# A change to a kernel

A Trainium2 kernel in raw Bass. Each change is traced through the code before it is run; then its result is given, and at the end why.

## The inputs

From the reference program:

~~~python
kernel_name = 'mk_gnn_resnorm_d1_gnn_r32_e8a216'
_drawn_inputs = setup_inputs
def setup_inputs(seed: int=0):
    np.random.seed(seed)
    _w = jnp.asarray
    def _rec_inputs():
        import jax
        import jax.numpy as jnp
        _gk = jax.random.key(seed)
        x = -0.0005121 + 1.001 * jax.random.normal(jax.random.fold_in(_gk, 1), (3125, 64), jnp.float32)
        _s = jax.random.randint(jax.random.fold_in(_gk, 2), (25000,), 0, 3125, jnp.int32)
        _d = jax.random.randint(jax.random.fold_in(_gk, 3), (25000,), 0, 3125, jnp.int32)
        _loop = jnp.arange(3125, dtype=jnp.int32)
        src = jnp.concatenate([_s, _d, _loop])
        dst = jnp.concatenate([_d, _s, _loop])
        _o = jnp.argsort(dst, stable=True)
        src = src[_o]
        dst = dst[_o]
        edge_weight1 = jax.random.uniform(jax.random.fold_in(_gk, 12), (53125, 1), jnp.float32, 0.0, 0.999999)
        return (x, src, dst, edge_weight1)
    x, src, dst, edge_weight1 = _rec_inputs()
    def _L0_gnn_setup():
        import jax, jax.numpy as jnp
        import numpy as np
        N_NODES = 50000
        N_EDGES = 25000
        NODE_NF = 64
        HIDDEN_NF = 128
        def _linear_params(key, fan_in, fan_out):
            kw, kb = jax.random.split(key)
            bound = 1.0 / np.sqrt(fan_in)
            W = jax.random.uniform(kw, (fan_in, fan_out), minval=-bound, maxval=bound, dtype=jnp.float32)
            b = jax.random.uniform(kb, (fan_out,), minval=-bound, maxval=bound, dtype=jnp.float32)
            return (W, b)
        key = jax.random.key(seed)
        ks = jax.random.split(key, 8)
        h = jax.random.normal(ks[0], (N_NODES, NODE_NF), dtype=jnp.float32)
        row = jax.random.randint(ks[1], (N_EDGES,), 0, N_NODES)
        col = jax.random.randint(ks[2], (N_EDGES,), 0, N_NODES)
        dist = jax.random.uniform(ks[3], (N_EDGES, 1), dtype=jnp.float32)
        eW1, eb1 = _linear_params(ks[4], 2 * NODE_NF + 1, HIDDEN_NF)
        eW2, eb2 = _linear_params(ks[5], HIDDEN_NF, HIDDEN_NF)
        nW1, nb1 = _linear_params(ks[6], HIDDEN_NF + NODE_NF, HIDDEN_NF)
        nW2, nb2 = _linear_params(ks[7], HIDDEN_NF, NODE_NF)
        return {'h': h, 'row': row, 'col': col, 'dist': dist, 'eW1': eW1, 'eb1': eb1, 'eW2': eW2, 'eb2': eb2, 'nW1': nW1, 'nb1': nb1, 'nW2': nW2, 'nb2': nb2}
    _L0_gnn_all = _L0_gnn_setup()
    _L0_gnn_in = {k: v for k, v in _L0_gnn_all.items() if k in ('eW1', 'eb1', 'eW2', 'eb2', 'nW1', 'nb1', 'nW2', 'nb2')}
    del _L0_gnn_all
    return {'x': x, 'src': src, 'dst': dst, 'edge_weight1': edge_weight1, 'L0_gnn_eW1': _L0_gnn_in['eW1'], 'L0_gnn_eb1': _L0_gnn_in['eb1'], 'L0_gnn_eW2': _L0_gnn_in['eW2'], 'L0_gnn_eb2': _L0_gnn_in['eb2'], 'L0_gnn_nW1': _L0_gnn_in['nW1'], 'L0_gnn_nb1': _L0_gnn_in['nb1'], 'L0_gnn_nW2': _L0_gnn_in['nW2'], 'L0_gnn_nb2': _L0_gnn_in['nb2']}
def setup_inputs(seed=0):
    import zlib
    import numpy as np
    out = dict(_drawn_inputs(seed))
    spreads = {}
    factors = {'edge_weight1': 39.441, 'L0_gnn_nb1': 4.257}
    for name, (base, spread) in spreads.items():
        noise = np.random.default_rng([zlib.crc32(name.encode()), seed]).standard_normal(out[name].shape)
        drawn = base * np.exp(spread * noise) if base else spread * noise
        out[name] = jnp.asarray(drawn.astype(out[name].dtype))
    for name, factor in factors.items():
        out[name] = (out[name] * factor).astype(out[name].dtype)
    return out
~~~

## The kernel

This version passes the check below. Parts that the changes do not touch are left out, as marked.

~~~python
from contextlib import ExitStack
import concourse.bass as bass
from concourse import mybir
F32 = mybir.dt.float32
BF16 = mybir.dt.bfloat16
I32 = mybir.dt.int32
ALU = mybir.AluOpType
ACT = mybir.ActivationFunctionType
AX = mybir.AxisListType
ENG = mybir.EngineType
NODES, NF, HID = 3125, 64, 128
EDGES = 53125
LO = 125
WIN = NODES // LO
EP = 125
ECOL = EDGES // EP
SLOT = 128
GT = 4
SPLITS = 3
EPS = 1e-5
ROUND = 1.5 * 2.0 ** 23
LOAD = [50, 30, 40, 42, 54, 52, 52, 52, 53]
CHUNKS = len(LOAD)
COL0 = [sum(LOAD[:k]) for k in range(CHUNKS)]
EVEN = [n + n % 2 for n in LOAD]
# ... lines 26 to 33 left out
TILES = FLUSH + WIN
GROUPS = TILES // GT
TABLE = 512
CMAX, NMAX, BATCH = max(COLS), max(EVEN), 6
V = 4
MERGED = 4
HALF = WIN // 2 + 1
WSPLIT = [(0, HALF), (HALF, WIN)]
RING = 6
# ... lines 43 to 48 stand in the diff
assert all(EP * COL0[k] // SLOT + FULL[k] <= TABLE for k in range(CHUNKS)) and EP * max(LOAD) + SLOT <= 8000
def chunk_of(g):
    for k in range(CHUNKS):
        if GT * (g + 1) <= SURE[k]:
# ... lines 53 to 137 left out
FLUSH_GROUP = FLUSH // GT
TIGHT = FLUSH_GROUP - 4
# ... lines 140 to 157 left out
def build(nc, x, src, dst, edge_weight, eW1, eb1, eW2, eb2, nW1, nb1, nW2, nb2, out):
    with ExitStack() as ctx:
        def sb(name, shape, dt=F32):
            return ctx.enter_context(nc.sbuf_tensor(name, shape, dt))
        def ps(name, shape, dt=F32):
            return ctx.enter_context(nc.psum_tensor(name, shape, dt))
# ... lines 164 to 170 left out
        iota0_b = sb("iota0_b", [128, 128], BF16)
        iota1_b = sb("iota1_b", [128, 128], BF16)
        iota_w = sb("iota_w", [EP, WIN, 2], BF16)
# ... lines 174 to 176 left out
        ident_f = sb("ident_f", [128, 128])
        ident_b = sb("ident_b", [128, 128], BF16)
        minus_b = sb("minus_b", [128, 128], BF16)
        before = sb("before", [128, 128])
        ones = sb("ones", [128, 128])
        w1_sb = sb("w1_sb", [2 * NF, 2, 2, HID])
        eb1_sb = sb("eb1_sb", [HID, 1])
        w2_sb = sb("w2_sb", [HID, HID])
        wc_row = sb("wc_row", [1, HID])
        wc_part = sb("wc_part", [SPLITS, SPLITS, HID], BF16)
        b2_sb = sb("b2_sb", [128, HID])
# ... lines 188 to 191 left out
        nb2_sb = sb("nb2_sb", [LO, NF])
# ... lines 193 to 208 left out
        load = sb("load", [EP, ECOL, V, 2], BF16)
# ... lines 210 to 215 left out
        total, run_end, run_prev, rank, carried, summed, rounded, tiles, tiles_upto, base = (
# ... lines 217 to 241 left out
        q_rows = sb("q_rows", [128, RING, GT, HID])
        hot = sb("hot", [128, HOT_RING, GT, 128], BF16)
        hot32 = sb("hot32", [128, 4, GT, LO])
        hotT = sb("hotT", [128, TURNED, GT * 128], BF16)
        h1 = sb("h1", [128, 2, GT * 128])
        e2 = sb("e2", [128, 2, GT * 128])
        hT_first = sb("hT_first", [HID, LO])
        n2_sum = sb("n2_sum", [HID, 1])
        yc = x_sb[:].rearrange("p (b f) -> p b f", b=WIN)
        square = sb("square", [LO, NF])
        squared = sb("squared", [LO, 1 + len(ACT_SQUARES), GT, NF])
        stat = sb("stat", [LO, 4, WIN])
# ... lines 254 to 256 left out
        turn_ps = ps("turn_ps", [128, 512])
        hotT_ps = turn_ps[:, 0:256].bitcast(BF16)
        restT_ps = turn_ps[0:V * WIN, 256:320].bitcast(BF16)
# ... lines 260 to 262 left out
        dest_ps = [t[0:V * WIN, 64:65] for t in flat_ps]
        upto_ps = [t[0:WIN, 66:67] for t in flat_ps]
        window_ps = [t[0:1, 128:256] for t in flat_ps]
# ... lines 266 to 286 stand in the diff
         hot_ready, w_placed, hotT_ps_ready, hotT_ready, hot32_ready, step_ready, pre_ready, h1_ready, e_ready, e2_ready, seg_ready,
         agg_added, agg_whole, hx_ps_ready, hx_ready, x_centred, hid_ps_ready, hid_summed, hid_ready, y_ready, y_read, ln_var, ln_squared, ln_squares, ln_sd, ln_done, ln_inverse, ln_first, out_stored) = (
            sem(n) for n in names)
        rows_in = [sem(f"rows_in{i}") for i in range(RING)]
        HOTS = [2 if k < MERGED else 1 + V for k in range(CHUNKS) for _ in batches(k)]
# ... lines 292 to 309 left out
        def _(sp):
            def load_nodes(c0, c1, landed):
                for a, b in ROWS:
                    sp.dma_start(src_i[a:b, c0:c1], src.rearrange("(p t) -> p t", p=EP)[a:b, c0:c1]).then_inc(landed, 16)
# ... lines 314 to 319 left out
            sp.dma_start(eb1_sb[:], eb1.rearrange("(f a) -> f a", a=1)).then_inc(w2_in, 16)
            sp.dma_start(wc_row[:], eW1[2 * NF:2 * NF + 1, :]).then_inc(wc_row_in, 16)
            sp.dma_start(w2_sb[:], eW2).then_inc(w2_in, 16)
            sp.dma_start(b2_sb[:], eb2.rearrange("(a f) -> a f", a=1).to_broadcast([128, HID])).then_inc(b2_in, 16)
            for e in range(2):
                sp.dma_start(n1x_sb[NF * e:NF * e + NF, e, :], nW1[0:NF, :]).then_inc(nodes_in, 16)
            sp.dma_start(n1a_sb[:], nW1[NF:NF + HID, :]).then_inc(nodes_in, 16)
            sp.dma_start(nb1_sb[:], nb1.rearrange("(f a) -> f a", a=1)).then_inc(nodes_in, 16)
            sp.dma_start(n2_sb[:], nW2).then_inc(nodes_in, 16)
            sp.dma_start(nb2_sb[:], nb2.rearrange("(a f) -> a f", a=1).to_broadcast([LO, NF])).then_inc(nodes_in, 16)
            q_rows_out = q_table.rearrange("(p b) f -> p b f", b=WIN)
            for n0, n1 in ((0, 7), (7, len(PAIRS))):
                sp.wait_ge(work_read, USE_PQ + n1)
# ... lines 333 to 335 left out
            sp.wait_ge(wc_copied, SPLITS)
            sp.dma_start(p_table[LO:128].rearrange("p b s f -> p b (s f)"),
                         wc_part[:].rearrange("p s f -> p (s f)").unsqueeze(1).to_broadcast([SPLITS, WIN, SPLITS * HID])) \
                .then_inc(wc_in, 16)
# ... lines 340 to 346 left out
        def _(act):
            A = nc.scalar
# ... lines 349 to 361 left out
            def load_twice(v, a, b):
                t = w_in if v == 0 else enc_i[:, v - 1, :]
                A.activation(load[:, a:b, v, :], twice(high(t, a, b)), ACT.Copy).then_inc(load_ready, 1)
# ... lines 365 to 368 left out
            def split_weights(k):
# ... lines 370 to 376 left out
                for s in range(SPLITS):
                    if s == 1:
                        act.wait_ge(w_split, k + 1)
                    for t0, size, cols in where:
                        if cols.start:
                            last.then_inc(w_full, 1)
                            act.wait_ge(w_full, s + 1)
                        last = A.activation(table(w_parts, t0, size, SPLITS)[:, :, s], parts[s][:, cols], ACT.Copy)
                    if s == 0 and k < CHUNKS - 1:
                        A.activation(rest[:], bank[:, :, n:n + WIN], ACT.Copy).then_inc(rest_ready, 1)
                last.then_inc(w_parted, 1)
# ... lines 388 to 391 left out
            for n, (q0, q1) in enumerate(PAIR_SPANS):
                act.wait_ge(work_ready, n + 1)
                r = 2 * NF if 2 * q1 <= WIN else NF
                A.activation(xT[0:r, q0:q1, :],
                             work_ps[n % 4][0:r, 0:(q1 - q0) * LO].rearrange("p (b l) -> p b l", b=q1 - q0),
                             ACT.Copy).then_inc(work_read, 1)
            for q, (b0, b1) in enumerate(PAIRS):
                n = b1 - b0
                act.wait_ge(work_ready, USE_PQ + q + 1)
                both = work_ps[(USE_PQ + q) % 4][0:LO, 0:2 * n * HID].rearrange("p (q b f) -> p q b f", q=2, b=n)
                A.activation(p_table[0:LO, b0:b1, 0, :], both[:, 0], ACT.Copy)
                A.activation(q_sb[:, b0:b1, :], both[:, 1], ACT.Copy).then_inc(work_read, 1)
# ... lines 404 to 408 left out
            def copy_part(i):
                s, b0, b1 = PARTS[i]
                act.wait_ge(work_ready, USE_PARTS + i + 1)
                A.activation(p_table[0:LO, b0:b1, s, :],
                             work_ps[(USE_PARTS + i) % 4][0:LO, 0:(b1 - b0) * HID].rearrange("p (b f) -> p b f", b=b1 - b0),
                             ACT.Copy).then_inc(work_read, 1)
            for s in range(SPLITS):
# ... lines 416 to 422 stand in the diff
                if i == 4:
                    split_weights(0)
                if i == 9:
                    load_coded(1)
            act.wait_ge(w2_in, 32)
            def place_weights(g):
# ... lines 429 to 431 left out
                A.activation(hot[:, g % HOT_RING, :, LO:128], w_parts[:, GT * g:GT * g + GT, :], ACT.Copy).then_inc(w_placed, 1)
            def convert(g):
                if g >= 4:
                    act.wait_ge(*seg_done(g - 4))
                A.activation(hot32[:, g % 4], hot[:, g % HOT_RING, :, 0:LO], ACT.Copy).then_inc(hot32_ready, 1)
            def turned(g):
                act.wait_ge(*turn_done(g))
                if g >= TURNED:
                    act.wait_ge(*first_done(g - TURNED))
                if g in CARRY_AT:
                    A.activation(restT[:], restT_ps, ACT.Copy).then_inc(restT_ready, 1)
                A.activation(hotT[:, g % TURNED, :], hotT_ps, ACT.Copy).then_inc(hotT_ready, 1)
            def silu1(m):
# ... lines 445 to 456 stand in the diff
                act.wait_ge(q_stored, 64)
                A.activation(hx[:, b0 * LO:b1 * LO], hid_banks[n][:, 0:(b1 - b0) * LO], ACT.Copy).then_inc(hx_ready, 1)
            def hidden(n):
# ... lines 460 to 465 left out
                A.activation(hT[:, n % 4, 0:(b1 - b0) * LO] if n else hT_first[:], hid_sb[:, n % 2, 0:(b1 - b0) * LO], ACT.Silu,
                             bias=nb1_sb[:, 0:1]).then_inc(hid_ready, 1)
            def first_squares():
                act.wait_ge(y_read, 1)
                for b in range(*OUT_SPANS[0]):
                    act.wait_ge(ln_var, b)
                    A.activation(square[:], yc[:, b, :], ACT.Square, accum_out=stat[:, 1, b:b + 1]).then_inc(ln_var, 1)
            def squares(i):
                b0, b1 = OUT_SPANS[i]
                act.wait_ge(y_read, i + 1)
                A.activation(squared[:, 1 + ACT_SQUARES.index(i), 0:b1 - b0, :], yc[:, b0:b1, :], ACT.Square).then_inc(ln_squared, 1)
            def deviation(i):
                b0, b1 = LAST_SPLIT[i]
                act.wait_ge(ln_var, OUT_SPANS[0][1])
                act.wait_ge(ln_squares, max(SUMMED.index(j) for j in SUMMED if OUT_SPANS[j][1] <= b1) + 1)
# ... lines 481 to 492 stand in the diff
            turned(1)
            place_weights(2)
# ... lines 495 to 500 stand in the diff
                if m <= TIGHT:
# ... lines 502 to 522 stand in the diff
                    if name == NODE_X:
                        node_x(n)
                n = m - FLUSH_GROUP - 3
# ... lines 526 to 542 left out
        def _(pool):
            P = nc.gpsimd
            P.iota(part_i[:], pattern=[[0, 1]], base=0, channel_multiplier=1).then_inc(iotas_ready, 1)
            P.iota(iota_i[:], pattern=[[1, 512]], base=0, channel_multiplier=0).then_inc(iotas_ready, 1)
            P.iota(dest_i[:], pattern=[[128, V], [1, WIN]], base=0, channel_multiplier=0).then_inc(iotas_ready, 1)
# ... lines 548 to 562 left out
            for g in range(GROUPS):
                if g == 0 or chunk_of(g) != chunk_of(g - 1):
                    pool.wait_ge(index_ready, chunk_of(g) + 1)
                if g >= RING:
                    pool.wait_ge(*first_done(g - RING))
                for j in range(GT):
# ... lines 569 to 571 left out
                    ).then_inc(rows_in[g % RING], 16)
# ... lines 573 to 577 left out
        def _(pe):
            def mm(o, lhsT, rhs, start, stop, **kw):
                return nc.tensor.matmul(o, lhsT, rhs, start=start, stop=stop, **kw)
            def sort(k, i):
# ... lines 582 to 586 left out
                for b in range(m):
                    last = mm(sort_ps[k % 2][:, :, 0:c], row_hot[:, n % SORTS, b, :], load_hot[:, n % SORTS, b, :, 0:c],
# ... lines 589 to 591 left out
            def part(name, k, i):
# ... lines 593 to 596 left out
                elif name == DEST:
                    pe.wait_ge(dest_ready, k + 1)
                    last = mm(upto_ps[bank_of(k)], tiles_upto[0:1, :], ones[0:1, 0:1], True, True)
                    if k:
                        last = mm(dest_ps[k % 2], dest_row[:].rearrange("p v b -> p (v b)"), ones[0:1, 0:1], True, True)
                    last.then_inc(dests_ready, 1)
# ... lines 603 to 616 left out
            pe.wait_ge(ident_ready, 1)
            for n, (q0, q1) in enumerate(PAIR_SPANS):
                for q in range(q0, q1):
                    b0, b1 = PAIRS[q]
                    last = nc.tensor.transpose(work_ps[n % 4][0:(b1 - b0) * NF, (q - q0) * LO:(q - q0 + 1) * LO],
                                               x_sb[:, b0 * NF:b1 * NF], ident_f[0:LO, 0:LO])
                last.then_inc(work_ready, 1)
            pe.wait_ge(w1_in, 32)
            pe.wait_ge(zeros_ready, 3)
            for q, (b0, b1) in enumerate(PAIRS):
                n = b1 - b0
                pe.wait_ge(work_read, max(q // 4, USE_PQ + q - 4) + 1)
                mm(work_ps[(USE_PQ + q) % 4][0:LO, 0:2 * n * HID].rearrange("p (q b f) -> p q b f", q=2, b=n),
                   xT[0:n * NF, q, :], w1_sb[0:n * NF, :, 0:n, :], True, True).then_inc(work_ready, 1)
                if q == 0:
                    pe.wait_ge(consts_ready, 1)
                    pe.wait_ge(fills_ready, FILLS)
                    part(OFFSET, 0, 0)
            def p_part(i):
# ... lines 636 to 638 left out
                pe.wait_ge(work_read, max(u - 4, part_use(s - 1, b1)) + 1)
# ... lines 640 to 643 left out
                for t in range(s):
                    last = mm(o, minus_b[0:LO, 0:LO], p_table[0:LO, b0:b1, t, :], False, t == s - 1)
                last.then_inc(work_ready, 1)
# ... lines 647 to 649 left out
                    p_part(next(parts))
            pe.wait_ge(wc_row_in, 16)
            for s in range(SPLITS):
# ... lines 653 to 661 stand in the diff
                sort(0, i)
                if i in (1, 3, 5):
                    p_parts(1)
            def turn(g):
# ... lines 666 to 668 left out
                for j in range(GT):
                    last = nc.tensor.transpose(hotT_ps[:, j * 128:(j + 1) * 128], hot[:, g % HOT_RING, j, :], ident_b[:])
                if g in CARRY_AT:
                    pe.wait_ge(rest_ready, CARRY_AT[g])
                    last = nc.tensor.transpose(restT_ps, rest[:].rearrange("p v b -> p (v b)"), ident_b[:])
                return last
            p_flat = p_table[:].rearrange("p b s f -> p (b s f)")
            def first_layer(m):
                if m == 0 or chunk_of(m) != chunk_of(m - 1):
                    pe.wait_ge(w_split, chunk_of(m) + 1)
                windows = nc.values_load_multi_w_load_instructions(
                    p_at[0:1, GT * m:GT * m + GT], engines=(ENG.PE,), min_val=0, max_val=(WIN - 1) * SPLITS * HID,
# ... lines 681 to 700 stand in the diff
                pe.wait_ge(e2_ready, m + 1)
                pe.wait_ge(hot32_ready, m + 1)
                if m >= 1:
                    pe.wait_ge(agg_added, m * GT)
                for j in range(GT):
                    last = mm(seg_ps[:, j * LO:(j + 1) * LO], e2[:, m % 2, j * HID:(j + 1) * HID],
                              hot32[:, m % 4, j, :], True, True)
                return last
            def x_part(n):
# ... lines 710 to 712 left out
                for first in firsts:
                    q0, q1 = first // 2, (b1 - 1 - first) // 2 + first // 2 + 1
                    last = mm(out[:, first - b0:b1 - b0:2, :], n1x_sb[:, first % 2, :], xT[:, q0:q1, :],
# ... lines 716 to 724 left out
            def hidden(n):
# ... lines 726 to 731 left out
                pe.wait_ge(agg_added, GT * (FLUSH_GROUP + n + 1))
                mm(hid_banks[n][:, 0:(b1 - b0) * LO], n1a_sb[:], agg[0][:, b0 * LO:b1 * LO], True, True) \
                    .then_inc(hid_ps_ready, 1)
            def node_out(i):
# ... lines 736 to 738 left out
                if i == 0:
                    pe.wait_ge(x_centred, 1)
                    pe.wait_ge(hotT_ready, GROUPS)
                if i >= 4:
                    pe.wait_ge(y_read, i - 2)
                for b in range(b0, b1):
                    at = b - SPANS[n][0]
                    h = hT_first[:] if at < 0 else hT[:, n % 4, at * LO:(at + 1) * LO]
                    last = mm(y_banks[i][0:LO, (b - b0) * NF:(b - b0 + 1) * NF], h, n2_sb[:], True, True)
                last.then_inc(y_ready, 1)
# ... lines 749 to 756 left out
            p_parts(1)
            part(WINDOW, 1, 0)
            p_parts(3)
# ... lines 760 to 776 stand in the diff
                        last.then_inc(hotT_ps_ready, 1)
                if 4 <= m <= TIGHT:
                    last = segment(m - 4)
                if m <= TIGHT:
                    last.then_inc(step_ready, 1)
# ... lines 782 to 784 left out
                if m == TIGHT:
                    segment(m - 3).then_inc(seg_ready, 1)
                    second_layer(m - 1).then_inc(e_ready, 1)
                    segment(m - 2).then_inc(seg_ready, 1)
                    second_layer(m).then_inc(e_ready, 1)
                if m >= TIGHT:
                    segment(m - 1).then_inc(seg_ready, 1)
                if m > TIGHT:
                    second_layer(m).then_inc(e_ready, 1)
# ... lines 794 to 800 left out
            segment(GROUPS - 1).then_inc(seg_ready, 1)
# ... lines 802 to 807 left out
        def _(dve):
            D = nc.vector
            steps = [0]
            def mark(ins):
                steps[0] += 1
                ins.then_inc(v_done, 1)
                return steps[0]
            def done(step):
                dve.wait_ge(v_done, step)
            def then(ins):
                done(mark(ins))
# ... lines 819 to 821 left out
            D.tensor_scalar(ident_f[:], iota_f[:, 0:128], part_f[:, 0:1], None, ALU.is_equal).then_inc(ident_ready, 1)
# ... lines 823 to 828 left out
            dve.wait_ge(ident_ready, 1)
            mark(D.tensor_copy(ident_b[:], ident_f[:]))
            done(steps[0])
            D.tensor_scalar(minus_b[:], ident_f[:], -1.0, None, ALU.mult).then_inc(consts_ready, 1)
# ... lines 833 to 846 left out
            def part(name, k, i):
# ... lines 848 to 850 left out
                n, m, c0 = LOAD[k], EVEN[k], COL0[k]
                win3, count3 = (t[:, 0:WIN * m].rearrange("p (b t) -> p b t", b=WIN) for t in (in_win, count))
                full = float(FULL[k])
                if name == MATCH:
                    shape = [EP, WIN, m // 2, 2]
# ... lines 856 to 862 stand in the diff
                    if i == 0:
                        if k >= 2:
                            dve.wait_ge(w_parted, k - 1)
                        then(D.tensor_copy(one, ones[0:EP, 0:1]))
                    done(scanned[k, 0])
                    scanned[k, i + 1] = mark(D.tensor_tensor_scan(
                        count[:, a:b], one.to_broadcast([EP, b - a]), in_win[:, a:b], 0.0, ALU.mult, ALU.add))
                elif name == TOTAL:
                    done(scanned[k, 2])
                    mark(D.tensor_copy(run_end[:], count3[:, :, m - 1]))
                    for a, b in WSPLIT:
                        last = mark(D.tensor_copy(run_prev[:, a + 1:b], count3[:, a:b - 1, m - 1]))
# ... lines 875 to 877 left out
                elif name == OFFSET:
# ... lines 879 to 881 left out
                    then(D.tensor_scalar(rounded[:], summed[:], 1.0 / SLOT, -(SLOT / 2 - 0.5) / SLOT, ALU.mult, ALU.add))
                    then(D.tensor_scalar(tiles[:], rounded[:], ROUND, -ROUND, ALU.add, ALU.add))
                    mark(D.tensor_tensor_scan(tiles_upto[:], ones[0:EP, 0:WIN], tiles[:], 0.0, ALU.mult, ALU.add))
                    then(D.scalar_tensor_tensor(base[:], tiles[:], -float(SLOT), base[:], ALU.mult, ALU.add))
                    if k == 0:
                        then(D.scalar_tensor_tensor(base[:], tiles_upto[:], float(ENC), base[:], ALU.mult, ALU.add))
# ... lines 888 to 894 stand in the diff
                    then(D.scalar_tensor_tensor(dest_t[:, 1, :], tiles[0:1, :], 0.5, dest_t[:, 0, :], ALU.is_ge, ALU.mult))
                    D.scalar_tensor_tensor(dest_row[:], dest_t[:, 1, :].unsqueeze(1).to_broadcast([1, V, WIN]), full,
                                           dest_c[:], ALU.add, ALU.add).then_inc(dest_ready, 1)
                    then(D.tensor_copy(queue_i[:, k + 1:k + 2], queue_f[:, k + 1:k + 2]))
                elif name == CARRIED:
                    mark(D.scalar_tensor_tensor(carried[:], tiles[:], -float(SLOT), summed[:], ALU.mult, ALU.add))
                    then(D.tensor_tensor(queue_f[:, 1:2], queue_f[:, 0:1], tiles_upto[0:1, WIN - 1:WIN], ALU.add))
                    D.tensor_copy(queue_i[:, 1:2], queue_f[:, 1:2]).then_inc(dest_ready, 1)
                    dve.wait_ge(dest_ready, 1)
                elif name == SUM:
                    halves = [(0, m // 2), (m // 2, m)]
                    p3 = [place[h][:, 0:WIN * (b - a)].rearrange("p (b t) -> p b t", b=WIN) for h, (a, b) in enumerate(halves)]
# ... lines 907 to 913 stand in the diff
                    then(D.tensor_tensor(p3[i][:, HALF:WIN], p3[i][:, HALF:WIN], win3[:, HALF:WIN, a:b], ALU.mult))
                    picked[i] = mark(D.tensor_reduce(slot[:, a:b], p3[i].rearrange("p b t -> p t b"), AX.X, ALU.add))
                elif name == SLOTS:
                    done(picked[1])
                    s, t, u, w, d = (q[:, 0:m] for q in (slot, tile, up, whole, delta))
                    then(D.tensor_scalar(t, s, 1.0 / ENC, (8000.0 - (ENC / 2 - 0.5)) / ENC, ALU.mult, ALU.add))
# ... lines 920 to 930 left out
                elif name == DEST:
# ... lines 932 to 937 left out
                    if k:
                        D.tensor_scalar(dest_hot[:, :, 0:COLS[k]],
                                        iota_f[0:V * WIN, :].rearrange("p (v c) -> p v c", v=V)[:, :, 0:COLS[k]],
                                        dest_col[:, 0:1], None, ALU.is_equal).then_inc(to_ready, 1)
                elif name == WINDOW:
# ... lines 943 to 946 left out
                    D.tensor_scalar(agg_at[0:1, where], window_ps[bank_of(k)][:, 0:FULL[k]], float(LO), None,
                                    ALU.mult).then_inc(window_read, 1)
# ... lines 949 to 956 left out
                elif name == NODES_OF:
                    nodes(*CODED[k])
                elif name == ENCODE:
                    encode(*CODED[k])
            def residual(i):
# ... lines 962 to 976 stand in the diff
                if k and k not in starts:
                    starts[k] = nc.values_load_multi_w_load_instructions(
                        queue_i[0:1, k:k + 1], engines=(ENG.DVE,), min_val=0, max_val=EP * COL0[k] // SLOT,
# ... lines 980 to 983 left out
            def sort(k, i):
                c, n = COLS[k], BAT0[k] + i
                a, m = batches(k)[i]
                q, c0 = n % SORTS, COL0[k] + a
                if n >= SORTS:
                    if n - SORTS in SIGNALLED:
                        dve.wait_ge(sort_mm, SIGNALLED.index(n - SORTS) + 1)
                    else:
# ... lines 992 to 999 stand in the diff
                made = mark(D.tensor_tensor(pairs(col_hot[:, q, 0:m, 0:c]), iota(c), each(col2[:, a:a + m, :], c), ALU.is_equal))
                D.tensor_tensor(pairs(row_hot[:, q, 0:m, :]), iota(SLOT), each(row2[:, a:a + m, :], SLOT),
                                ALU.is_equal).then_inc(hots_ready, 1)
                done(made)
                if k < MERGED:
# ... lines 1005 to 1015 stand in the diff
                bits = [bank[:, v, 0:c].bitcast(I32) for v in range(V)]
                where = [(queue(k), n, slice(0, n))]
                if k == CHUNKS - 1:
# ... lines 1019 to 1050 left out
                done(left)
                D.tensor_tensor(w_rest[:, 2, 0:c], w_rest[:, 0, 0:c], w_rest[:, 1, 0:c], ALU.subtract).then_inc(w_split, 1)
                dve.wait_ge(w_split, k + 1)
            def one_hots(g):
                if g >= HOT_RING:
# ... lines 1056 to 1062 stand in the diff
                if m <= FLUSH_GROUP:
                    windows = nc.values_load_multi_w_load_instructions(
                        agg_at[0:1, GT * m:GT * m + GT], engines=(ENG.DVE,), min_val=0, max_val=(WIN - 1) * LO,
                        skip_runtime_bounds_check_because="a window's number is a count of 24 comparisons")[1]
                    dve.wait_ge(*seg_done(m))
                    for j in range(GT):
                        if m * GT + j >= 2:
                            dve.wait_ge(agg_added, m * GT + j - 1)
                        o = agg[j % 2][:, bass.ds(windows[j], LO)]
                        D.tensor_tensor(o, o, seg_ps[:, j * LO:(j + 1) * LO], ALU.add).then_inc(agg_added, 1)
                else:
                    dve.wait_ge(agg_whole, m - FLUSH_GROUP + 1)
                    dve.wait_ge(*seg_done(m))
                    for j in range(GT):
                        o = agg[0][:, (GT * m + j - FLUSH) * LO:(GT * m + j - FLUSH + 1) * LO]
                        D.tensor_tensor(o, o, seg_ps[:, j * LO:(j + 1) * LO], ALU.add).then_inc(agg_added, 1)
            def merge(n):
                b0, b1 = SPANS[n]
                dve.wait_ge(agg_added, GT * (FLUSH_GROUP + 1))
# ... lines 1082 to 1092 left out
            def add_out(i):
# ... lines 1094 to 1098 left out
                D.tensor_tensor(yc[:, b0:b1, :], yc[:, b0:b1, :],
                                y_banks[i][0:LO, 0:w * NF].rearrange("p (b f) -> p b f", b=w), ALU.add).then_inc(y_read, 1)
# ... lines 1101 to 1104 left out
            def sum_squares(i):
# ... lines 1106 to 1109 left out
                D.tensor_reduce(stat[:, 1, b0:b1], at, AX.X, ALU.add).then_inc(ln_squares, 1)
                dve.wait_ge(ln_squares, SUMMED.index(i) + 1)
            def inverse(i):
                b0, b1 = LAST_SPLIT[i]
                dve.wait_ge(ln_sd, i + 1)
                D.reciprocal(stat[:, 0, b0:b1], stat[:, 2, b0:b1]).then_inc(ln_inverse, 1)
            def scale(i):
                b0, b1 = LAST_SPLIT[i]
                dve.wait_ge(ln_inverse, i + 1)
                D.tensor_tensor(yc[:, b0:b1, :], yc[:, b0:b1, :],
                                stat[:, 0, b0:b1].unsqueeze(2).to_broadcast([LO, b1 - b0, NF]), ALU.mult).then_inc(ln_done, 1)
# ... lines 1121 to 1127 left out
            encode(*CODED[0])
            for name, i in ((OFFSET, 0), (SUM, 0), (SUM, 1), (SLOTS, 0)):
                part(name, 0, i)
# ... lines 1131 to 1137 stand in the diff
            one_hots(2)
            part(WINDOW, 0, 0)
            dve.wait_ge(src_rest_in, 32)
# ... lines 1141 to 1143 left out
            dve.wait_ge(agg_clear, 2)
# ... lines 1145 to 1206 left out
~~~

## The check

Each version is built for the chip and then run in the instruction-level simulator with its race detector on. The run must end, and the outputs must be finite and agree with the reference within bounds. A version can fail by a data race, a semaphore race, a deadlock, NaN or inf, wrong values, a read of memory that it has not written, or a refusal by the build. The simulator fills memory that was never written with NaN and refuses most reads of bytes that still belong to an earlier tile.

## Change 1, to the kernel above

~~~diff
--- before.py
+++ after.py
@@ -43,6 +43,7 @@
 HOT_RING = 5
 SORTS = 3
 TURNED = 3
+LAYERS = 3
 ENC = 8192
 TAG = 1 << 29
 assert sum(LOAD) == ECOL and TILES % GT == 0 and all(n % 2 == 0 for n in LOAD[:-1]) and V * CMAX <= 512
@@ -266,21 +267,35 @@
         def bank_of(k):
             return k % 2 if k else 1
         one_ps = [t[0:EP, 511:512] for t in flat_ps]
-        pre_ps = [ps(f"pre_ps{i}", [128, 512]) for i in range(2)]
-        e_ps = [ps(f"e_ps{i}", [128, 512]) for i in range(2)]
+        layer_ps = [ps(f"layer_ps{i}", [128, 512]) for i in range(LAYERS)]
         seg_ps = ps("seg_ps", [128, 512])
-        y_banks = [turn_ps, e_ps[1], pre_ps[0], e_ps[0], turn_ps, pre_ps[0]]
+        const_ps = ps("const_ps", [128, 512])
+        def pre_of(m):
+            return layer_ps[m % LAYERS]
+        def e_of(m):
+            return layer_ps[m % LAYERS if m <= TIGHT else (m - 1) % LAYERS]
+        last_e = e_of(GROUPS - 1)
+        others = [t for t in layer_ps if t is not last_e]
+        y_banks = [turn_ps, last_e, others[0], others[1], turn_ps, others[0]]
+        iota0_c = const_ps[0:EP, 0:64].bitcast(BF16)
+        iota1_c = const_ps[:, 64:128].bitcast(BF16)
+        iota_w_c = const_ps[0:EP, 128:128 + WIN].bitcast(BF16).rearrange("p (b e) -> p b e", e=2)
+        base_c = const_ps[0:EP, 160:160 + WIN]
+        nb2_c = const_ps[0:LO, 408:408 + NF]
+        mean_c = const_ps[0:LO, 472:472 + WIN]
+        def load_c(c):
+            return const_ps[0:EP, 192:192 + V * c]
         hid_banks = [flat_ps[0], flat_ps[1]] * 3 + [flat_ps[0]]
-        work_ps = [pre_ps[0], pre_ps[1], e_ps[0], e_ps[1]]
+        work_ps = layer_ps + [seg_ps]
         names = ("src_in src_rest_in dst_in w_landed x_in w1_in wc_row_in w2_in nodes_in iotas_ready fills_ready zeros_ready "
-                 "v_done ident_ready consts_ready e_set b2_in bias_ready agg_clear work_ready work_read wc_in "
+                 "v_done ident_ready consts_ready b2_in bias_ready agg_clear work_ready work_read wc_in "
                  "wc_ps_ready wc_copied q_stored enc_ready load_ready "
                  "totals_ready offsets_ready dest_ready dests_ready upto_ready window_ready window_read rest_ready restT_ready "
                  "to_ready hots_ready sort_mm sorted_ready index_ready sort_read w_split w_full w_parted "
                  "hot_ready w_placed hotT_ps_ready hotT_ready hot32_ready step_ready pre_ready h1_ready e_ready e2_ready seg_ready "
                  "agg_added agg_whole hx_ps_ready hx_ready x_centred hid_ps_ready hid_summed hid_ready y_ready y_read ln_var ln_squared ln_squares ln_sd ln_done ln_inverse ln_first out_stored").split()
         (src_in, src_rest_in, dst_in, w_landed, x_in, w1_in, wc_row_in, w2_in, nodes_in, iotas_ready, fills_ready, zeros_ready,
-         v_done, ident_ready, consts_ready, e_set, b2_in, bias_ready, agg_clear, work_ready, work_read, wc_in,
+         v_done, ident_ready, consts_ready, b2_in, bias_ready, agg_clear, work_ready, work_read, wc_in,
          wc_ps_ready, wc_copied, q_stored, enc_ready, load_ready,
          totals_ready, offsets_ready, dest_ready, dests_ready, upto_ready, window_ready, window_read, rest_ready, restT_ready,
          to_ready, hots_ready, sort_mm, sorted_ready, index_ready, sort_read, w_split, w_full, w_parted,
@@ -416,7 +431,7 @@
                 if s:
                     copy_part(s - 1)
                 act.wait_ge(wc_ps_ready, s + 1)
-                A.activation(wc_part[:, s, :], seg_ps[0:SPLITS, 0:HID], ACT.Copy).then_inc(wc_copied, 1)
+                A.activation(wc_part[:, s, :], turn_ps[0:SPLITS, 0:HID], ACT.Copy).then_inc(wc_copied, 1)
             clear(agg[1])
             for i in range(2, len(PARTS)):
                 copy_part(i)
@@ -445,12 +460,12 @@
                 act.wait_ge(*first_done(m))
                 if m >= 2:
                     act.wait_ge(*second_done(m - 2))
-                A.activation(h1[:, m % 2, :], pre_ps[m % 2][:], ACT.Silu, bias=eb1_sb[:, 0:1]).then_inc(h1_ready, 1)
+                A.activation(h1[:, m % 2, :], pre_of(m)[:], ACT.Silu, bias=eb1_sb[:, 0:1]).then_inc(h1_ready, 1)
             def silu2(m):
                 act.wait_ge(*second_done(m))
                 if m >= 2:
                     act.wait_ge(*seg_done(m - 2))
-                A.activation(e2[:, m % 2, :], e_ps[m % 2][:], ACT.Silu).then_inc(e2_ready, 1)
+                A.activation(e2[:, m % 2, :], e_of(m)[:], ACT.Silu).then_inc(e2_ready, 1)
             def node_x(n):
                 b0, b1 = SPANS[n]
                 act.wait_ge(hx_ps_ready, n + 1)
@@ -481,12 +496,10 @@
                 A.activation(stat[:, 2, b0:b1], stat[:, 1, b0:b1], ACT.Sqrt, bias=eps_sb[:, 0:1],
                              scale=1.0 / NF).then_inc(ln_sd, 1)
             def put_bias(m):
-                A.activation(e_ps[m % 2][:].rearrange("p (j f) -> p j f", j=GT), b2_sb[:].unsqueeze(1).to_broadcast([128, GT, HID]),
+                act.wait_ge(h1_ready, m + 1 if m <= TIGHT else m)
+                A.activation(e_of(m)[:].rearrange("p (j f) -> p j f", j=GT), b2_sb[:].unsqueeze(1).to_broadcast([128, GT, HID]),
                              ACT.Copy).then_inc(bias_ready, 1)
             act.wait_ge(b2_in, 16)
-            act.wait_ge(e_set, 1)
-            put_bias(0)
-            put_bias(1)
             place_weights(0)
             turned(0)
             place_weights(1)
@@ -495,6 +508,8 @@
             for m in range(GROUPS):
                 if m > TIGHT:
                     silu2(m - 1)
+                elif m >= 2:
+                    silu2(m - 2)
                 for name, k, i in VECTOR.get(m - 1, ()):
                     if name == READ:
                         split_weights(k)
@@ -502,21 +517,18 @@
                     place_weights(m + 3)
                     turned(m + 2)
                 silu1(m)
-                if 2 <= m <= TIGHT:
-                    silu2(m - 2)
                 if m == TIGHT:
+                    put_bias(m)
                     silu2(m - 1)
                 if TIGHT < m < GROUPS - 2:
                     turned(m + 2)
                 if TIGHT < m < GROUPS - 3:
                     place_weights(m + 3)
                 convert(m)
-                if 2 <= m <= TIGHT:
-                    act.wait_ge(e2_ready, m - 1)
-                    put_bias(m - 2)
-                if m == TIGHT or TIGHT < m < GROUPS - 1:
-                    act.wait_ge(e2_ready, m)
-                    put_bias(m - 1)
+                if m < TIGHT:
+                    put_bias(m)
+                elif TIGHT < m < GROUPS - 1:
+                    put_bias(m + 1)
                 if m in CODED_STEP:
                     load_coded(CODED_STEP[m])
                 for name, n, i in TENSOR.get(m, ()):
@@ -653,9 +665,9 @@
                 if s:
                     p_parts(1)
                     pe.wait_ge(wc_copied, s)
-                last = mm(seg_ps[0:SPLITS, 0:HID], ones[0:1, 0:SPLITS], wc_row[:], True, s == 0)
+                last = mm(turn_ps[0:SPLITS, 0:HID], ones[0:1, 0:SPLITS], wc_row[:], True, s == 0)
                 for t in range(s):
-                    last = mm(seg_ps[0:SPLITS, 0:HID], minus_b[0:SPLITS, 0:SPLITS], wc_part[:, t, :], False, t == s - 1)
+                    last = mm(turn_ps[0:SPLITS, 0:HID], minus_b[0:SPLITS, 0:SPLITS], wc_part[:, t, :], False, t == s - 1)
                 last.then_inc(wc_ps_ready, 1)
             sort(0, 0)
             for i in range(1, len(batches(0))):
@@ -681,20 +693,20 @@
                     skip_runtime_bounds_check_because="a window's number is a count of 24 comparisons")[1]
                 pe.wait_ge(rows_in[m % RING], 16 * GT * (m // RING + 1))
                 pe.wait_ge(hotT_ready, m + 1)
-                if m >= 2:
-                    pe.wait_ge(h1_ready, m - 1)
+                if m >= LAYERS:
+                    pe.wait_ge(e2_ready, m - 2 if m <= TIGHT + 1 else m - 1)
                 for j in range(GT):
-                    o = pre_ps[m % 2][:, j * 128:(j + 1) * 128]
-                    mm(o, q_rows[:, m % RING, j, :], ident_f[:], True, False, is_transpose=True)
+                    o = pre_of(m)[:, j * 128:(j + 1) * 128]
+                    mm(o, q_rows[:, m % RING, j, :], ident_f[:], j == 0, False, is_transpose=True, skip_group_check=True)
                     for s in range(SPLITS):
                         last = mm(o, p_flat[:, bass.ds(windows[j] + s * HID, HID)],
-                                  hotT[:, m % TURNED, j * 128:(j + 1) * 128], False, s == SPLITS - 1)
+                                  hotT[:, m % TURNED, j * 128:(j + 1) * 128], False, s == SPLITS - 1, skip_group_check=True)
                 return last
             def second_layer(m):
                 pe.wait_ge(h1_ready, m + 1)
                 pe.wait_ge(bias_ready, m + 1)
                 for j in range(GT):
-                    last = mm(e_ps[m % 2][:, j * HID:(j + 1) * HID], h1[:, m % 2, j * 128:(j + 1) * 128], w2_sb[:],
+                    last = mm(e_of(m)[:, j * HID:(j + 1) * HID], h1[:, m % 2, j * 128:(j + 1) * 128], w2_sb[:],
                               False, True, skip_group_check=True)
                 return last
             def segment(m):
@@ -760,17 +772,14 @@
             pe.wait_ge(work_read, USES)
             pe.wait_ge(wc_in, 16)
             pe.wait_ge(w2_in, 32)
-            for t in e_ps:
-                last = mm(t[:], ident_b[:], ident_b[:].unsqueeze(1).to_broadcast([128, GT, 128]), True, True)
-            last.then_inc(e_set, 1)
             turn(0).then_inc(hotT_ps_ready, 1)
             turn(1).then_inc(hotT_ps_ready, 1)
             for m in range(GROUPS):
+                if 2 <= m <= TIGHT:
+                    second_layer(m - 2)
                 first = first_layer(m)
                 if m > TIGHT:
                     first.then_inc(pre_ready, 1)
-                if 2 <= m <= TIGHT:
-                    second_layer(m - 2)
                 if m + 2 < GROUPS:
                     last = turn(m + 2)
                     if m > TIGHT:
@@ -856,7 +865,7 @@
                     scanned[k, 0] = mark(D.tensor_tensor(
                         win3.rearrange("p b (t e) -> p b t e", e=2),
                         win_b[:, c0:c0 + m].rearrange("p (t e) -> p t e", e=2).unsqueeze(1).to_broadcast(shape),
-                        iota_w[:].unsqueeze(2).to_broadcast(shape), ALU.is_equal))
+                        (iota_w_c if k else iota_w[:]).unsqueeze(2).to_broadcast(shape), ALU.is_equal))
                 elif name == SCAN:
                     a, b = (m * w for w in WSPLIT[i])
                     one = one_ps[k % 2]
@@ -888,7 +897,7 @@
                         return
                     mark(D.scalar_tensor_tensor(carried[:], tiles[:], -float(SLOT), summed[:], ALU.mult, ALU.add))
                     mark(D.tensor_tensor(dest_t[:, 0, :], tiles_upto[0:1, :], tiles[0:1, :], ALU.subtract))
-                    then(D.scalar_tensor_tensor(base[:], tiles_upto[:], float(ENC), base[:], ALU.mult, ALU.add))
+                    then(D.scalar_tensor_tensor(base_c, tiles_upto[:], float(ENC), base[:], ALU.mult, ALU.add))
                     then(D.scalar_tensor_tensor(dest_t[:, 0, :], dest_t[:, 0, :], -full, iota_f[0:1, 0:WIN],
                                                 ALU.add, ALU.subtract))
                     mark(D.tensor_tensor(queue_f[:, k + 1:k + 2], queue_f[:, k:k + 1], tiles_upto[0:1, WIN - 1:WIN], ALU.add))
@@ -907,7 +916,7 @@
                     if i == 0:
                         for h, (a, b) in enumerate(halves):
                             added[h] = mark(D.tensor_tensor(
-                                p3[h], count3[:, :, a:b], base[:].unsqueeze(2).to_broadcast([EP, WIN, b - a]), ALU.add))
+                                p3[h], count3[:, :, a:b], (base_c if k else base[:]).unsqueeze(2).to_broadcast([EP, WIN, b - a]), ALU.add))
                     a, b = halves[i]
                     done(added[i])
                     mark(D.tensor_tensor(p3[i][:, 0:HALF], p3[i][:, 0:HALF], win3[:, 0:HALF, a:b], ALU.mult))
@@ -962,15 +971,16 @@
                 wide = [LO, WIN, NF]
                 if i == 0:
                     dve.wait_ge(nodes_in, 96)
-                    then(D.tensor_tensor(yc, yc, nb2_sb[:].unsqueeze(1).to_broadcast(wide), ALU.add))
+                    then(D.tensor_copy(nb2_c, nb2_sb[:]))
+                    then(D.tensor_tensor(yc, yc, nb2_c.unsqueeze(1).to_broadcast(wide), ALU.add))
                     then(D.tensor_reduce(n2_sum[:], n2_sb[:], AX.X, ALU.add))
                     then(D.scalar_tensor_tensor(n2_sb[:], n2_sum[:].to_broadcast([HID, NF]), -1.0 / NF, n2_sb[:], ALU.mult, ALU.add))
                 elif i == 1:
-                    mark(D.tensor_reduce(stat[:, 3, 0:HALF], yc[:, 0:HALF, :], AX.X, ALU.add))
+                    mark(D.tensor_reduce(mean_c[:, 0:HALF], yc[:, 0:HALF, :], AX.X, ALU.add))
                 elif i == 2:
-                    then(D.tensor_reduce(stat[:, 3, HALF:WIN], yc[:, HALF:WIN, :], AX.X, ALU.add))
+                    then(D.tensor_reduce(mean_c[:, HALF:WIN], yc[:, HALF:WIN, :], AX.X, ALU.add))
                 else:
-                    D.scalar_tensor_tensor(yc, stat[:, 3, :].unsqueeze(2).to_broadcast(wide), -1.0 / NF, yc,
+                    D.scalar_tensor_tensor(yc, mean_c.unsqueeze(2).to_broadcast(wide), -1.0 / NF, yc,
                                            ALU.mult, ALU.add).then_inc(x_centred, 1)
             starts = {}
             def queue(k):
@@ -992,8 +1002,15 @@
                         dve.wait_ge(step_ready, SORT_STEP[n - SORTS] + 2)
                 if i == 0:
                     dve.wait_ge(load_ready, 1 + (V - 1) * (min(k, 3) + 1))
+                    if k:
+                        dve.wait_ge(hots_ready, sum(HOTS[:n]))
+                        then(D.tensor_copy(load_c(LOAD[k]), load[:, c0:c0 + LOAD[k], :, :].rearrange("p c v e -> p (c v e)").bitcast(F32)))
+                if k:
+                    values = load_c(LOAD[k])[:, V * a:V * (a + m)].bitcast(BF16).rearrange("p (m v e) -> p m v e", m=m, v=V)
+                else:
+                    values = load[:, c0:c0 + m, :, :]
                 def iota(width):
-                    return iota0_b[0:EP, 0:width].rearrange("p (a b) -> p a b", b=2).unsqueeze(1) \
+                    return (iota0_c if k else iota0_b[0:EP, :])[:, 0:width].rearrange("p (a b) -> p a b", b=2).unsqueeze(1) \
                         .to_broadcast([EP, m, width // 2, 2])
                 def each(t, width):
                     return t.unsqueeze(2).to_broadcast([EP, m, width // 2, 2])
@@ -1005,11 +1022,11 @@
                     wide = [EP, m, V, c // 2, 2]
                     D.tensor_tensor(load_hot[:, q, 0:m, :, 0:c].rearrange("p m v (a b) -> p m v a b", b=2),
                                     pairs(col_hot[:, q, 0:m, 0:c]).unsqueeze(2).to_broadcast(wide),
-                                    load[:, c0:c0 + m, :, :].unsqueeze(3).to_broadcast(wide), ALU.mult).then_inc(hots_ready, 1)
+                                    values.unsqueeze(3).to_broadcast(wide), ALU.mult).then_inc(hots_ready, 1)
                     return
                 for v in range(V):
                     D.tensor_tensor(pairs(load_hot[:, q, 0:m, v, 0:c]), pairs(col_hot[:, q, 0:m, 0:c]),
-                                    each(load[:, c0:c0 + m, v, :], c), ALU.mult).then_inc(hots_ready, 1)
+                                    each(values[:, :, v, :], c), ALU.mult).then_inc(hots_ready, 1)
             def read_sorted(k):
                 n, c = FULL[k], COLS[k]
                 bank = sort_ps[k % 2]
@@ -1056,7 +1073,7 @@
                     dve.wait_ge(*turn_done(g - HOT_RING))
                     dve.wait_ge(hot32_ready, g - HOT_RING + 1)
                 D.tensor_tensor(pairs(hot[:, g % HOT_RING]),
-                                iota1_b[:].rearrange("p (a b) -> p a b", b=2).unsqueeze(1).to_broadcast([128, GT, 64, 2]),
+                                iota1_c.rearrange("p (a b) -> p a b", b=2).unsqueeze(1).to_broadcast([128, GT, 64, 2]),
                                 lo2[:, GT * g:GT * g + GT, :].unsqueeze(2).to_broadcast([128, GT, 64, 2]),
                                 ALU.is_equal).then_inc(hot_ready, 1)
             def add_segments(m):
@@ -1131,7 +1148,11 @@
             for i in range(len(batches(0))):
                 sort(0, i)
             read_sorted(0)
+            mark(D.tensor_copy(const_ps[0:EP, 0:64], iota0_b[0:EP, :].bitcast(F32)))
+            mark(D.tensor_copy(const_ps[:, 64:128], iota1_b[:].bitcast(F32)))
+            mark(D.tensor_copy(const_ps[0:EP, 128:128 + WIN], iota_w[:].rearrange("p b e -> p (b e)").bitcast(F32)))
             part(CARRIED, 0, 0)
+            done(steps[0])
             one_hots(0)
             part(DEST, 0, 0)
             one_hots(1)
~~~

### Trace

1. The hunks in order.
- Constants: `LAYERS = 3`.
- PSUM: `pre_ps` ×2 and `e_ps` ×2 become `layer_ps` ×3 plus `const_ps`. `pre_of`, `e_of`, `y_banks`, `work_ps` and the const views are defined. Semaphore `e_set` goes.
- ACT and PE: the `wc_part` scratch moves from `seg_ps` to `turn_ps`.
- ACT: `silu1` and `silu2` use the new banks.
- ACT: `put_bias` waits on `h1_ready`, and its prologue calls go.
- ACT loop: `silu2(m - 2)` moves to the front and the `put_bias` calls are re-placed.
- PE: `first_layer` waits on `e2_ready` and starts only at `j == 0`. `second_layer` writes `e_of(m)`.
- PE loop: the `e_set` matmuls go and `second_layer(m - 2)` precedes `first_layer(m)`.
- DVE: iotas, base, load values, nb2 and means are read through `const_ps`.

2. Banks. Four full-bank tensors (2 pre, 2 e) are replaced by four (3 layer, 1 const), so the total is unchanged. Columns of `const_ps` are: iota0 0:64, iota1 64:128, iota_w 128:153, base 160:185, load 192 to at most 192+4·54=408, nb2 408:472, means 472:497. They are disjoint and below 512.

3. Does accumulation still land on the bias? `first_layer` starts at `j == 0`, which by the Trainium skill's PSUM page clears the whole bank's written bits. The fp32 transposes at j=1..3 then overwrite and set the bits of their own columns. All 512 columns are set after j=3, so after `silu1(m)` ACT's bias write into the same bank is accumulated onto by `second_layer` with start False. For m > TIGHT, `e_of(m)` is `pre_of(m-1)`'s bank, also fully set. This replaces the removed `e_set` matmuls.

4. Bank reuse. Group m reuses bank m%3. For m up to TIGHT+1 the last user was e of m-3, and `e2_ready >= m-2` means `silu2(m-3)` is done. For m=TIGHT+2 the bank held e of TIGHT-1, and the wait is `e2_ready >= TIGHT+1`, more than enough. For later m, bank m%3 = (m-3)%3 held e of m-2, and `e2_ready >= m-1` is exactly that `silu2`. This is ordered.

5. Early steps, with T for TIGHT. PE step 3: `second_layer(1)` waits `h1_ready` 2 and `bias_ready` 2; ACT step 1 gives both. `first_layer(3)` waits `e2_ready` 1: `silu2(0)` heads ACT step 2. Its wait is `second_done(0)`, whose definition is left out; PE's printed order places `second_layer(0)` in step 2, before that step's `step_ready`. No cycle shows here.

6. Step T. PE runs `second_layer(T-2)`, `first_layer(T)`, `segment(T-4)`, then `segment(T-3)`, `second_layer(T-1)` (`bias_ready` T, from ACT step T-1), `segment(T-2)`, and `second_layer(T)` (`bias_ready` T+1). ACT does `silu1(T)`, then `put_bias(T)`, then `silu2(T-1)`. That matches.

7. How many `put_bias` calls does ACT now make? The sites are:
- `if m == TIGHT: put_bias(m)`: group T.
- `if m < TIGHT: put_bias(m)`: groups 0..T-1.
- `elif TIGHT < m < GROUPS - 1: put_bias(m + 1)`: m=T+1..GROUPS-2, so groups T+2..GROUPS-1.

Group T+1 gets none. The increments are T+1 up to step T, then GROUPS-2-T, in all GROUPS-1. The wait in `second_layer(m)` is `pe.wait_ge(bias_ready, m + 1)`, so the last asks for GROUPS.

8. Could the missing call sit in omitted ACT lines? The old count is 2 in the prologue, T-1 from `2 <= m <= TIGHT`, and GROUPS-1-T from `m == TIGHT or TIGHT < m < GROUPS - 1`: GROUPS exactly. No other call was needed before, lines 481 to 525 are all printed, and the omitted ACT lines are not altered. The old code's second call at `m == TIGHT`, `put_bias(m - 1)`, filled group T+1, and it has no successor.

9. Steps past T. At step T+1 PE does `first_layer(T+1)`, `segment(T)`, then `second_layer(T+1)` on `bias_ready` T+2. ACT's `put_bias(T + 2)`, writing bank (T+1)%3, supplies that value. The matmul however writes `e_of(T+1)` = bank T%3, which still holds group T's whole result. Group T+1 therefore adds onto e(T): a finite wrong sum. It is ordered after `silu2(T)`, since `segment(T)` already waited `e2_ready` T+1, so no race is raised there.

10. From then on each `second_layer(m)` is released by the bias of m+1. `put_bias(m+1)` follows `silu1(m)` in ACT step m, so the value m+1 arrives and the loop advances. The bias for m itself was written one step before, so contents are right after T+1. At m=GROUPS-1 the guard `m < GROUPS - 1` skips the call; `bias_ready` stays at GROUPS-1. PE waits for GROUPS for ever, `segment(GROUPS - 1)` is never issued, and nothing else increments that semaphore.

11. Const reads. The three copies come after `read_sorted(0)` and `done(steps[0])` precedes `one_hots(0)`. `load_c` is refilled only after `hots_ready` reaches `sum(HOTS[:n])`, so earlier readers are complete, and `then` orders the fill before its readers. `base_c`, `nb2_c` and `mean_c` are written by waited steps; `mean_c[:, 0:HALF]` is marked earlier and covered by the later `then`. Every Vector instruction printed has one PSUM tensor input, which the PSUM page allows, and the writes are fp32.

12. Scratch. `work_ps[3]` is `seg_ps`, whose first segment follows PE's `work_read` USES. `turn_ps` is reused by `turn(0)` after `wc_in` 16, which follows `wc_copied` SPLITS. Both close.

13. Weighing. The missing bias for group T+1 corrupts one group's sums, but outputs are compared only if the run ends. The short count, GROUPS-1 against a wait for GROUPS, stops PE on every schedule at the last group. No printed access races before that. The forecast is a hang.

Verdict before the run: it deadlocks (chance of passing: 3 in 100).

### Result

The version deadlocked.

~~~text
DeadlockException: Deadlock detected!
simulate(): machine quiescent with 23 timeline(s) still parked — deadlock:
  Core 0: PE is stuck at I-16610 (Matmult, kernel.py:592): bias_ready (Sem116) is 109 and must be >= 110. Everything found on this core that adds to it has run; ACT I-2093 (Activation, kernel.py:500) is the last in program order.
  Core 0: PL is stuck at I-3606 (TensorTensor, kernel.py:587): ln_inverse (Sem170) is 0 and must be >= 1. DVE I-22269 (Reciprocal, kernel.py:1132) would add 1, but comes 28 instructions after I-22224, where DVE is stuck; 2 more instructions would add to it.
  Core 0: ACT is stuck at I-2107 (EventSemaphore, just before kernel.py:468): e_ready (Sem152) is 11 and must be >= 12. PE I-16613 (Matmult, kernel.py:592) would add 1, but comes 3 instructions after I-16610, where PE is stuck.
  Core 0: SP is stuck at I-79 (DMACopy, kernel.py:358): l
~~~

## Trying a fix

Steps 7 to 10 found it: `bias_ready` (109, needs 110) lacks the call for group TIGHT + 1. Its bank still holds group TIGHT's result, so the repair supplies that `put_bias` after `silu2(TIGHT)`, with an `e2_ready` wait, and before the next bias.

~~~diff
--- before.py
+++ after.py
@@ -529,4 +529,7 @@
                     put_bias(m)
                 elif TIGHT < m < GROUPS - 1:
+                    if m == TIGHT + 1:
+                        act.wait_ge(e2_ready, m)
+                        put_bias(m)
                     put_bias(m + 1)
                 if m in CODED_STEP:
~~~

The calls now number GROUPS, in group order, so each `second_layer(m)` waits for its own bias. At step TIGHT + 1 `silu2(m - 1)` already precedes the new wait, so that wait cannot block, and it orders the bias write after the read of the bank. The remaining risk is the tail behind the hang: `node_out` now uses other banks, and its opening waits are left out. That risk is moderate. Chance of passing: 79 in 100.

The patched version passed the check.

The pass confirms that one more `put_bias` in step `TIGHT` + 1 frees the last group, and that the `node_out` tail, left open in the forecast, raised nothing; the patched version was not run on a chip. The patch cures the fault and keeps the three-bank rotation. The forecast's "cannot block" holds only as "cannot deadlock": the wait still holds ACT until `silu2(m - 1)` has completed. The bias could also go, with its `e2_ready` wait, directly after `silu2(m - 1)` at the head of that step. The `e2_ready` wait was not tested apart from the call.

## Why change 1 failed

The rule that decides the case is in `second_layer(m)`: its wait for `bias_ready` at `m + 1` asks for one `put_bias` per group, written in group order. Before the change, two prologue calls, `TIGHT` - 1 calls up to step `TIGHT` and `GROUPS` - 1 - `TIGHT` from the other branch made exactly `GROUPS`. A chip would hang too, because the counter can never reach the last wait (not run).

The trace in hindsight. The forecast was right. Steps 7 and 10 decided it, and step 8's old total of `GROUPS` also recounts. Step 5 leaned on the left-out definition of `second_done`; the result shows no stall there. Step 11 is too broad where it gives every printed Vector instruction one PSUM tensor input: several, such as the copy of `iota0_b`, have none, and the rule needs only at most one. Step 8's inference about the left-out ACT lines is settled by the message, which finds no further adder. The second fault, group `TIGHT` + 1 adding onto the earlier group's result in step 9, is not shown by the failing run. The patched version does not have it, since the added call writes that bias.

To carry over. When a change moves per-group producer calls across a phase boundary where the group index shifts from `m` to `m + 1`, list the groups each branch serves and compare their total with the consumer's last wait.
